# A change to a kernel

A Trainium2 kernel in Tile for eight cores. Each change is traced through the code before it is run; then its result is given, and at the end why.

## The inputs

From the reference program:

~~~python
kernel_name = 'mk_conv_attn_hybrid_d2_conv_nchw384_2a8d00'
~~~

The reference program's inputs, by name, type and shape, before any split over the cores:

~~~text
x: bfloat16 [8, 384, 32, 32]
L0_conv_qkv_w: bfloat16 [384, 1152]
L0_conv_qkv_b: bfloat16 [1152]
L0_conv_proj_w: bfloat16 [384, 384]
L0_conv_proj_b: bfloat16 [384]
L0_conv_mlp_w1: bfloat16 [2, 192]
L0_conv_mlp_b1: bfloat16 [192]
L0_conv_mlp_w2: bfloat16 [192, 8]
L0_conv_mlp_b2: bfloat16 [8]
L1_attn_qkv_w: bfloat16 [1152, 384]
L1_attn_proj_w: bfloat16 [384, 384]
L1_attn_proj_b: bfloat16 [384]
L1_ffn_W1: bfloat16 [1536, 384]
L1_ffn_b1: bfloat16 [1536]
L1_ffn_W2: bfloat16 [384, 1536]
L1_ffn_b2: bfloat16 [384]
~~~

## The kernel

This version passes the check below. Parts that the changes do not touch are left out, as marked.

~~~python
import math
from collections import deque
from contextlib import ExitStack
import numpy as np
import ml_dtypes
import concourse.bass as bass
import concourse.tile as tile
from concourse import mybir
from concourse.libnrt import PhysicalAddress
from concourse.replica_groups import get_dma_mask_from_physical, logical_to_physical_core_id
F32 = mybir.dt.float32
BF = mybir.dt.bfloat16
ALU = mybir.AluOpType
ACTF = mybir.ActivationFunctionType
AX = mybir.AxisListType
L = 128.0 - 1e-5
HOT = {(0, 1, 3), (1, 1, 2)}
BIG = 2.0**100
def input_shard_spec():
    return {"x": (("core_a", "core_b", "hbm"), None, None, None)}
def _consts():
    c = {}
    A = np.zeros((128, 3, 32), np.float32)
    AT = np.zeros((32, 3, 128), np.float32)
    for ch in range(384):
        A[ch % 128, ch // 128, ch // 12] = 1.0 / 12
        AT[ch // 12, ch // 128, ch % 128] = 1.0
    c["A"] = A.reshape(128, 96)
    c["AT"] = AT.reshape(32, 384)
    G1 = np.zeros((128, 12, 5), np.float32)
    for o in range(1535):
# ... lines 32 to 35 left out
    M = np.full((128, 2), BIG, np.float32)
    M[127, 0] = 0.0
# ... lines 38 to 43 left out
    for h in range(2):
        rows = slice(64 * h, 64 * h + 64)
        for t in range(4):
            i8[rows, t, 2 * t + h] = 1.0
            t8[2 * t + h, t, rows] = 1.0
    b = np.concatenate(
        [eye, eye - blk / 64.0, i8.reshape(128, 32), t8.reshape(128, 512), G1.reshape(128, 60), G2.reshape(128, 15)], 1
    )
    g = np.full((3, 63, 64), 31.0, np.float32)
    g[0] = np.arange(-31, 33)[None, :]
    g[1] = np.arange(-31, 32)[:, None]
    return c, b, g.reshape(3, 4032)
PE, ACT, DVE, POOL, SP = (
    mybir.EngineType.PE,
    mybir.EngineType.Activation,
    mybir.EngineType.DVE,
    mybir.EngineType.Pool,
    mybir.EngineType.SP,
)
OFF = dict(
    E=0, hid=32, xb=48, xg=54, xgr=150.25, grid=60, tabS=68, wqp=76.5, wq0=82.5, hold=32,
    w1n=132, wp1n=139, w1T=57.5, F1=48, F2=57, y1=66, t1b=66, tsq=72, xp=78,
    qT=90, kT=98, V0=106, O0=114, wp0n=122, OT0=126, t2=90, t2b=102, u=108, O1=114, tsq2=120,
    t1=132, V1=144, qk1=150.25, OT1=126, wp1T=162.25, AT=162.5, A=164, y2=132, res=144, rt2=150.25,
    f1n=6, f2n=15, ymx=26, ymn=27, gathA=30, gathB=0,
)
LIVE = {"t2", "rt2", "y1", "F2", "ymx", "ymn", "gathA", "gathB", "y2", "res"}
SAFE = dict(
    xb=0, wq0=6, wqp=13, xg=19, hid=28, grid=40, tabS=48, xgr=28, qT=34, kT=42, V0=50, E=102,
    w1n=134, wp1n=141, wp0n=143.5, A=146, AT=146.5, V1=156.25, sM=148, smb=162.375, sdg=25,
    w1T=6, wp1T=15.5, OT0=19, O0=102, t1=108, t1b=120, tsq=126, qk1=28, OT1=42, O1=48,
    t2b=102, tsq2=0, u=28, f1n=132, f2n=141, F1=6,
)
def kernel(tc: tile.TileContext, ins: dict, outs: list) -> None:
    nc = tc.nc
    out = outs[0]
    V, S, P, T = nc.vector, nc.scalar, nc.gpsimd, nc.tensor
    es = ExitStack()
    AR = es.enter_context(tc.tile_pool(name="arena", bufs=1))
    K = es.enter_context(tc.tile_pool(name="keep", bufs=1))
    W = es.enter_context(tc.tile_pool(name="work", bufs=2))
    PT = es.enter_context(tc.tile_pool(name="pt", bufs=8))
    dram = es.enter_context(tc.tile_pool(name="dram", bufs=1, space=bass.MemoryType.DRAM))
    psS = es.enter_context(tc.tile_pool(name="psS", bufs=2, space=bass.MemoryType.PSUM))
    psA = es.enter_context(tc.tile_pool(name="psA", bufs=2, space=bass.MemoryType.PSUM))
    psM = es.enter_context(tc.tile_pool(name="psM", bufs=2, space=bass.MemoryType.PSUM))
    cache, mode = {}, []
    def big(nm, shape, dt):
        key = nm if nm in LIVE or not mode else "safe_" + nm
        if key not in cache:
            cache[key] = AR.tile(shape, dt, name=key, offset=int((OFF if key == nm else SAFE)[nm] * 1024))
        return cache[key]
    def keep(shape, dt, name):
        if name not in cache:
            cache[name] = K.tile(shape, dt, name=name)
        return cache[name]
    def wf():
        return W.tile([128, 512], F32, name="wf", tag="wf", bufs=4)
    def wb():
        return W.tile([128, 512], BF, name="wb", tag="wb", bufs=8)
    def pm_():
        return psM.tile([128, 512], F32, name="pm")
    cf, cb, cg = _consts()
    def const(nm, arr, dt, eng):
        if dt == BF:
            arr = arr.astype(ml_dtypes.bfloat16)
        h = nc.inline_tensor(np.ascontiguousarray(arr))
        t = big(nm, list(arr.shape), dt) if nm in OFF else keep(list(arr.shape), dt, name="c_" + nm)
        eng.dma_start(out=t[:], in_=h[:, :])
        return t
    man = tc.manual_schedule(engines={PE, ACT, DVE, POOL})
    man.__enter__()
    rca = keep([128, 14, 8], F32, "rca")
    tbr = keep([128, 2], F32, "tbr")
    loaded = []
    def body(safe):
        w1m = keep([3, 192], BF, name="w1m")
        nc.sync.dma_start(out=w1m[0:2, :], in_=ins["L0_conv_mlp_w1"][:, :])
        grid = const("grid", cg, BF, nc.scalar)
        nc.sync.dma_start(out=w1m[2:3, :], in_=ins["L0_conv_mlp_b1"].rearrange("(o p) -> o p", o=1))
        S.preload_act_table_set("gelu_and_others")
        x = ins["x"].rearrange("o (t p) h w -> p (o t) (h w)", p=128)
        xb = big("xb", [128, 3, 1024], BF)
        nc.sync.dma_start(out=xb[:, 0, :], in_=x[:, 0, :])
        nc.sync.dma_start(out=xb[:, 1, :], in_=x[:, 1, :])
        nc.sync.dma_start(out=xb[:, 2, :], in_=x[:, 2, :])
        wq0 = big("wq0", [128, 3, 1152], BF)
        for ct in range(3):
            nc.sync.dma_start(out=wq0[:, ct, :], in_=ins["L0_conv_qkv_w"].rearrange("(t p) o -> p t o", p=128)[:, ct, :])
        cA = const("A", cf["A"], F32, nc.gpsimd)
        cAT = const("AT", cf["AT"], F32, nc.gpsimd)
        w2p = keep([128, 2, 32], BF, name="w2p")
        V.memset(w2p[:], 0.0)
        w2v = ins["L0_conv_mlp_w2"]
        nc.gpsimd.dma_start(out=w2p[:, 0, 0:8], in_=w2v[0:128, :])
        nc.gpsimd.dma_start(out=w2p[0:64, 1, 0:8], in_=w2v[128:192, :])
        nc.gpsimd.dma_start(out=w2p[64:128, 1, 0:8], in_=w2v[128:192, :])
        b2m = keep([128, 1], BF, name="b2m")
        V.memset(b2m[:], 0.0)
        for g in range(4):
            nc.gpsimd.dma_start(out=b2m[32 * g : 32 * g + 8, :], in_=ins["L0_conv_mlp_b2"].rearrange("(p o) -> p o", o=1))
        bq = keep([128, 8], BF, name="bq")
        V.memset(bq[:], 0.0)
        qkb = ins["L0_conv_qkv_b"]
        for h in range(2):
            nc.gpsimd.dma_start(
                out=bq[64 * h : 64 * h + 48, :], in_=qkb[0:768].rearrange("(j h d) -> d h j", h=2, d=48)[:, h, :]
            )
# ... lines 152 to 156 left out
        bv = keep([128, 3], BF, name="bv")
        w1n = big("w1n", [128, 9, 384], BF)
        nc.sync.dma_start(out=w1n[:], in_=ins["L1_attn_qkv_w"].rearrange("(t p) c -> p t c", p=128))
        wp0n = big("wp0n", [128, 3, 384], BF)
        nc.sync.dma_start(out=wp0n[:], in_=ins["L0_conv_proj_w"].rearrange("(t p) c -> p t c", p=128))
        nc.sync.dma_start(out=bv[:], in_=qkb[768:1152].rearrange("(t p) -> p t", p=128))
        bp0 = keep([128, 3], BF, name="bp0")
        nc.sync.dma_start(out=bp0[:], in_=ins["L0_conv_proj_b"].rearrange("(t p) -> p t", p=128))
        wp1n = big("wp1n", [128, 3, 384], BF)
        nc.sync.dma_start(out=wp1n[:], in_=ins["L1_attn_proj_w"].rearrange("(t p) c -> p t c", p=128))
        mhalf = keep([128, 4], F32, name="mhalf")
        P.memset(mhalf[:], -0.5)
        wqp = big("wqp", [128, 3, 8, 2, 64], BF)
        P.memset(wqp[:], 0.0)
        V1 = big("V1", [128, 8, 6, 65], BF)
        P.memset(V1[:, :, :, 64:65], 1.0)
        def warm(n):
            for _ in range(n):
                ps = pm_()
                T.matmul(ps[:], eye, cB[:, 288:800], start=True, stop=True)
        hid = big("hid", [128, 6 * 1008], BF)
        def hidden(k):
            ps = psS.tile([128, 2, 512], F32, name="ps")
            for q in range(2):
                if k < 4:
                    m0 = (2 * k + q) * 504
                    T.matmul(ps[:, q, 0:504], w1m[:, 0:128], grid[:, m0 : m0 + 504], start=True, stop=True)
                else:
                    for r in range(2):
                        m0 = r * 2016 + (2 * (k - 4) + q) * 504
                        T.matmul(
                            ps[64 * r : 64 * r + 64, q, 0:504], w1m[:, 128:192], grid[:, m0 : m0 + 504], start=True, stop=True
                        )
            S.activation(
                hid[:, k * 1008 : k * 1008 + 1008].rearrange("p (q n) -> p q n", q=2),
                ps[:, :, 0:504],
                ACTF.Gelu,
                scale=1.0 / 31.0,
            )
        w1rs = keep([128, 9], F32, name="w1rs")
        def rowsum(j):
            jk = wb()
            V.tensor_scalar(
                jk[:, 0:384], w1n[:, j, :], -1.0 / 384, None, op0=ALU.mult, op1=ALU.add, accum_out=w1rs[:, j : j + 1]
            )
        st = keep([128, 3, 2, 6], F32, name="st")
# ... lines 203 to 209 left out
        for k in range(5):
            hidden(k)
        pg = pm_()
        for ct in range(3):
            T.matmul(pg[0:32, 0:2], cA[:, ct * 32 : ct * 32 + 32], mv[:, ct, :], start=ct == 0, stop=False)
# ... lines 215 to 227 left out
        ps = psS.tile([128, 2, 512], F32, name="ps")
# ... lines 229 to 246 left out
        tab = cache.setdefault("tab", None) or dram.tile([8, 4032], BF, name="tab")
# ... lines 248 to 250 left out
        E = big("E", [128, 8, 2048], BF)
# ... lines 252 to 258 left out
        E4 = E[:].rearrange("p h (x u) -> p h x u", u=64)
# ... lines 260 to 273 left out
        def l0_qk(j, hf, eng="v"):
# ... lines 275 to 295 left out
        def l0_v(kt, eng="v"):
            ps = pm_()
            for ct in range(3):
                T.matmul(
                    ps[:, 0:384], xgr[:, ct, kt * 128 : kt * 128 + 128], wq0[:, ct, 768:1152], start=ct == 0, stop=ct == 2
                )
            src = ps[:, 0:384].rearrange("p (h d) -> p h d", d=48)
            if eng == "v":
                V.tensor_copy(V0[:, kt, :, 0:48], src)
            else:
                S.activation(V0[:, kt, :, 0:48], src, ACTF.Copy)
# ... lines 307 to 315 left out
        bp1f, fb1f, fb2f = vecf[:, 0:3], vecf[:, 3:15], vecf[:, 15:18]
# ... lines 317 to 319 left out
        onesf = keep([128, 128], F32, name="onesf")
        eyef = keep([128, 128], F32, name="eyef")
# ... lines 322 to 330 left out
        def late_x():
            pb = pm_()
            for ct in range(3):
                for k in range(3):
                    T.matmul(
                        pb[:, ct : ct + 1], wp0n[:, k, ct * 128 : ct * 128 + 128], bv[:, k : k + 1], start=k == 0, stop=k == 2
                    )
            V.tensor_tensor(bp0f[:], pb[:, 0:3], bp0[:], op=ALU.add)
        w1T = big("w1T", [128, 3, 1152], BF)
        wp1T = big("wp1T", [128, 3, 384], BF)
        def l1_weights():
            rs = w1rs
            for j0 in range(0, 9, 3):
                def red(j0=j0):
                    for j in range(j0, j0 + 3):
                        P.tensor_scalar(w1n[:, j, :], w1n[:, j, :], 1.0, rs[:, j : j + 1], op0=ALU.mult, op1=ALU.add)
                yield red
            for j0 in range(0, 9, 3):
                for ct in range(3):
                    def tr(j0=j0, ct=ct):
                        ps = pm_()
                        for j in range(j0, j0 + 3):
                            T.matmul(
                                ps[:, (j - j0) * 128 : (j - j0) * 128 + 128],
                                w1n[:, j, ct * 128 : ct * 128 + 128],
                                cen if j < 6 else eye,
                                start=True,
                                stop=True,
                            )
                        V.tensor_copy(w1T[:, ct, j0 * 128 : j0 * 128 + 384], ps[:, 0:384])
                    yield tr
            for ct in range(3):
                def trp(ct=ct):
                    ps = pm_()
                    for j in range(3):
                        T.matmul(
                            ps[:, j * 128 : j * 128 + 128], wp1n[:, j, ct * 128 : ct * 128 + 128], eye, start=True, stop=True
                        )
                    V.tensor_copy(wp1T[:, ct, :], ps[:, 0:384])
# ... lines 370 to 377 left out
        OT1 = big("OT1", [128, 2, 4, 384], BF)
        s0 = 48.0**-0.5
        class Block:
            def __init__(self, l, hf, p):
                self.l, self.hf, self.p = l, hf, p
                self.hs = slice(hf * 512, hf * 512 + 512)
                self.pt = {}
            def scores(self, kt, dst=None):
                k, q, o = (kT, qT, 0) if self.l == 0 else (qk1, qk1, 3)
                ps = psS.tile([128, 2, 512], F32, name="ps")
                for h in range(2):
                    r = slice(64 * h, 64 * h + 64)
                    T.matmul(
                        ps[:, h, :], k[r, o + self.p, kt * 128 : kt * 128 + 128], q[r, self.p, self.hs], start=True, stop=True
                    )
                pt = PT.tile([128, 2, 512], BF, name="pt", tag="pt", bufs=8) if dst is None else dst
                S.activation(pt[:], ps[:], ACTF.Exp, scale=s0 if self.l == 0 else 0.125)
                self.pt[kt] = pt
            def emult(self, kt, eng):
                off = 28 - 4 * kt
                pt = self.pt[kt][:].rearrange("p h (x y) -> p h x y", y=32)
                eng.tensor_tensor(
                    pt,
                    pt,
                    E4[:, 2 * self.p : 2 * self.p + 2, self.hf * 16 : self.hf * 16 + 16, off : off + 32],
                    op=ALU.mult,
                )
            def pv(self, kt, head=None):
                pt = self.pt[kt]
                if kt == 0 and head is None:
                    n = 1 if self.l == 0 else 2
                    self.acc = [psA.tile([128, 512], F32, name="acc") for r in range(n)]
                for h in range(2) if head is None else (head,):
                    for c in range(4):
                        if self.l == 0:
                            g = h * 4 + c
                            o, v = self.acc[0][:, g * 49 : g * 49 + 49], V0[:, kt, 2 * self.p + h, :]
                            first, last = g == 0, g == 7
                        else:
                            o, v = self.acc[h][:, c * 65 : c * 65 + 65], V1[:, kt, 2 * self.p + h, :]
                            first, last = c == 0, c == 3
                        T.matmul(
                            o, pt[:, h, c * 128 : c * 128 + 128], v, start=kt == 0 and first, stop=kt == 7 and last
                        )
            def exact(self):
                k, q, o = (kT, qT, 0) if self.l == 0 else (qk1, qk1, 3)
                n = 1 if self.l == 0 else 2
                self.acc = [psA.tile([128, 512], F32, name="acc") for r in range(n)]
                M, mb, dg = big("sM", [128, 512], F32), big("smb", [128, 512], F32), big("sdg", [128, 128], F32)
                def logits(kt, h):
                    ps = psS.tile([128, 2, 512], F32, name="ps")
                    r = slice(64 * h, 64 * h + 64)
                    T.matmul(
                        ps[:, 0, :],
                        k[r, o + self.p, kt * 128 : kt * 128 + 128],
                        q[r, self.p, self.hs],
                        start=True,
                        stop=True,
                    )
                    tq = wf()
                    if self.l == 0:
                        off = 28 - 4 * kt
                        V.scalar_tensor_tensor(
                            tq[:].rearrange("p (x y) -> p x y", y=32),
                            ps[:, 0, :].rearrange("p (x y) -> p x y", y=32),
                            s0,
                            E4[:, 2 * self.p + h, self.hf * 16 : self.hf * 16 + 16, off : off + 32],
                            op0=ALU.mult,
                            op1=ALU.add,
                        )
                    else:
                        V.tensor_scalar(tq[:], ps[:, 0, :], 0.125, None, op0=ALU.mult)
                    return tq
                for h in range(2):
                    for kt in range(8):
                        tq = logits(kt, h)
                        if kt == 0:
                            V.tensor_copy(M[:], tq[:])
                        else:
                            V.tensor_tensor(M[:], M[:], tq[:], op=ALU.max)
                    for c in range(4):
                        cs = slice(c * 128, c * 128 + 128)
                        ps = pm_()
                        T.transpose(ps[:, 0:128], M[:, cs], eyef[:])
                        mx = W.tile([128, 1], F32, name="mx")
                        V.tensor_reduce(mx[:], ps[:, 0:128], axis=AX.X, op=ALU.max)
                        V.tensor_scalar(dg[:], eyef[:], mx[:, 0:1], -1.0, op0=ALU.mult, op1=ALU.mult)
                        ps = pm_()
                        T.matmul(ps[:, 0:128], onesf[:], dg[:], start=True, stop=True)
                        V.tensor_copy(mb[:, cs], ps[:, 0:128])
                    for kt in range(8):
                        tq = logits(kt, h)
                        V.tensor_tensor(tq[:], tq[:], mb[:], op=ALU.add)
                        pt = PT.tile([128, 2, 512], BF, name="pt", tag="pt", bufs=8)
                        S.activation(pt[:, h, :], tq[:], ACTF.Exp)
                        self.pt[kt] = pt
                        self.pv(kt, h)
                self.finish()
            def finish(self):
                rc = rca[:, (0 if self.l == 0 else 8) + 4 * self.hf + self.p - self.l * self.hf, :]
                if self.l == 0:
                    a = self.acc[0][:, 0:392].rearrange("p (h c e) -> p h c e", h=2, e=49)
                    V.reciprocal(rc, a[:, :, :, 48])
                    V.tensor_tensor(
                        OT0[:, self.hf, :, self.p * 96 : self.p * 96 + 96].rearrange("p c (h d) -> p h c d", h=2),
                        a[:, :, :, 0:48],
                        rc.rearrange("p (h c) -> p h c", h=2).unsqueeze(3).to_broadcast([128, 2, 4, 48]),
                        op=ALU.mult,
                    )
                else:
                    for h in range(2):
                        a = self.acc[h][:, 0:260].rearrange("p (c e) -> p c e", e=65)
                        V.reciprocal(rc[:, 4 * h : 4 * h + 4], a[:, :, 64])
                        c0 = (2 * self.p + h) * 64
                        V.tensor_tensor(
                            OT1[:, self.hf, :, c0 : c0 + 64],
                            a[:, :, 0:64],
                            rc[:, 4 * h : 4 * h + 4].unsqueeze(2).to_broadcast([128, 4, 64]),
                            op=ALU.mult,
                        )
        def flip(l, hf, ct, eng="v"):
            OT, O = (OT0, O0) if l == 0 else (OT1, O1)
            ps = pm_()
            for c in range(4):
                T.matmul(
                    ps[:, c * 128 : c * 128 + 128], OT[:, hf, c, ct * 128 : ct * 128 + 128], eye, start=True, stop=True
                )
            if eng == "v":
                V.tensor_copy(O[:, ct, hf * 512 : hf * 512 + 512], ps[:])
            else:
                S.activation(O[:, ct, hf * 512 : hf * 512 + 512], ps[:], ACTF.Copy)
        chain, quick, back = deque(), deque(), []
        def drive(steps, pvs, post, rate):
            n, done, i, mul, last = len(steps), 0, 0, 0, 0
            when = {}
            while i < n or done < len(pvs) or chain or quick:
                if i < n:
                    b, kt, dst = steps[i]
# ... lines 516 to 518 left out
                for _ in range(2):
                    if done < len(pvs):
                        b, kt, lag = pvs[done]
                        if (id(b), kt) in when and when[id(b), kt] + lag <= i:
                            b.pv(kt)
                            done += 1
                            if kt == 7:
                                b.finish()
                                key = (b.l, b.hf, b.p)
                                for q, (gap, f) in enumerate(post.get(key, [])):
                                    if len(post[key]) == 1:
                                        quick.append((i + 2, f))
                                    else:
                                        chain.append((i + (0 if key in HOT else 2) if q == 0 else 0, gap, f))
                                if key == (1, 1, 2):
                                    late = [t for t in chain if t[2] in ffn_first]
                                    rest = [(0, t[1], t[2]) for t in chain if t[2] not in ffn_first]
                                    chain.clear()
                                    chain.extend(rest[:5] + [(0, 0, t[2]) for t in late] + rest[5:])
                busy = False
                while quick and quick[0][0] <= i:
                    quick.popleft()[1]()
                    busy = True
                for _ in range(rate(i)):
                    if chain and chain[0][0] <= i and last + chain[0][1] <= i:
                        chain.popleft()[2]()
                        last = i
                        busy = True
                live = [t for t in back if t[0] <= i]
                need = 0
                for j, t in enumerate(live):
                    need = max(need, -(-(j + 1) // max(1, t[1] - i)))
                if i < n and not busy and need == 0:
                    warm(1)
                for t in live[:need]:
                    t[2]()
                    back.remove(t)
                for _ in range(2):
                    if mul < i and mul < n and steps[mul][0].l == 0 and i >= 5:
                        b, kt, _ = steps[mul]
                        b.emult(kt, P if mul % 4 == 1 and (mul < 16 or 48 < mul < 58) else V)
                        when[id(b), kt] = i
                        mul += 1
                i += 1
        def l0_proj(hf, ct):
            hs = slice(hf * 512, hf * 512 + 512)
            ps = pm_()
            for k in range(3):
                T.matmul(ps[:], wp0n[:, k, ct * 128 : ct * 128 + 128], O0[:, k, hs], start=k == 0, stop=k == 2)
# ... lines 568 to 576 left out
        def l1_qk(hf, js, fast):
# ... lines 578 to 581 left out
                def mm(j=j):
                    ps = pm_()
                    for ct in range(3):
                        T.matmul(ps[:], w1T[:, ct, j * 128 : j * 128 + 128], t1b[:, ct, hs], start=ct == 0, stop=ct == 2)
                    raw, sq = wb(), wb()
                    V.tensor_copy(raw[:], ps[:])
                    if fast:
                        S.activation(sq[:], ps[:], ACTF.Square)
                    else:
                        V.tensor_tensor(sq[:], raw[:], raw[:], op=ALU.mult)
                    raws.append(raw)
                    sqs.append(sq)
                yield mm
            rt = []
            def nrm():
                r = W.tile([8, 512], BF, name="r8", bufs=2)
                rt.append(r)
                ps = pm_()
                for i in range(n):
                    T.matmul(ps[0 : 2 * n, :], i8[:, i, 0 : 2 * n], sqs[i][:], start=i == 0, stop=i == n - 1)
                ln = W.tile([8, 512], F32, name="ln8", bufs=1)
                S.activation(ln[0 : 2 * n, :], ps[0 : 2 * n, :], ACTF.Ln)
                S.activation(r[0 : 2 * n, :], ln[0 : 2 * n, :], ACTF.Exp, bias=cb63[0 : 2 * n, 0:1], scale=-0.5)
            yield nrm
            for i, j in enumerate(js):
                def ap(i=i, j=j):
                    bc = pm_()
                    T.matmul(bc[:], t8[0 : 2 * n, i, :], rt[0][0 : 2 * n, :], start=True, stop=True)
                    V.tensor_tensor(qk1[:, j, hs], raws[i][:], bc[:], op=ALU.mult)
                yield ap
        def l1_v(hf):
            rt = []
            def stats():
                r1 = W.tile([128, 4], F32, name="r1", bufs=2)
# ... lines 616 to 624 left out
                mm = W.tile([128, 4, 2], F32, name="mm")
                V.tensor_scalar(mm[:], ps[:, 0:8].rearrange("p (k q) -> p k q", q=2), 1.0 / 384, None, op0=ALU.mult)
                vr = W.tile([128, 4], F32, name="vr")
# ... lines 628 to 653 left out
        def mk(f, *a):
            return lambda: f(*a)
# ... lines 656 to 659 left out
        def l1_proj(hf, ct):
            hs = slice(hf * 512, hf * 512 + 512)
            ps = pm_()
            for p in range(3):
                T.matmul(ps[:], wp1T[:, p, ct * 128 : ct * 128 + 128], O1[:, p, hs], start=p == 0, stop=p == 2)
            V.scalar_tensor_tensor(t2[:, ct, hs], ps[:], bp1f[:, ct : ct + 1], t1[:, ct, hs], op0=ALU.add, op1=ALU.add)
            if hf == 0:
                P.tensor_copy(t2b[:, ct, hs], t2[:, ct, hs])
                V.tensor_tensor(tsq2[:, ct, hs], t2b[:, ct, hs], t2b[:, ct, hs], op=ALU.mult)
            else:
                S.activation(t2b[:, ct, hs], t2[:, ct, hs], ACTF.Copy)
                S.activation(tsq2[:, ct, hs], t2[:, ct, hs], ACTF.Square)
        def ln2(hf):
# ... lines 673 to 696 left out
            for ct in range(3):
                def b(ct=ct):
                    mn, rr = st2
                    df = wf()
                    (P if hf == 0 or ct == 2 else V).tensor_tensor(df[:], t2[:, ct, hs], mn[:], op=ALU.subtract)
                    V.tensor_tensor(u[:, ct, hs], df[:], rr[:], op=ALU.mult)
                yield b
        F1 = big("F1", [128, 3, 1536], BF)
        F2 = big("F2", [128, 12, 384], BF)
        def ffn_weights():
# ... lines 707 to 709 left out
            nc.sync.dma_start(out=f2n[:], in_=ins["L1_ffn_W2"].rearrange("(t p) c -> p t c", p=128))
            for (wn, nt, nf, G, mask, dst, cnt, nm) in (
                (f1n, 12, 384, G1, cM[:, 0:1], F1, 307 * 384, "1"),
                (f2n, 3, 1536, G2, cM[:, 1:2], F2, 76 * 1536, "2"),
            ):
                gm = keep([128, 5], F32, name="gm" + nm)
                mt = keep([128, nt], F32, name="mt" + nm)
                def mean(wn=wn, gm=gm, mt=mt, nt=nt, nf=nf, G=G):
                    ps = pm_()
                    pieces = [(k, f) for k in range(nt) for f in range(0, nf, 128)]
                    for i, (k, f) in enumerate(pieces):
                        T.matmul(
                            ps[:, 0:5],
                            wn[:, k, f : f + 128],
                            G[:, 5 * k : 5 * k + 5],
                            start=i == 0,
                            stop=i == len(pieces) - 1,
                        )
                    V.tensor_copy(gm[:], ps[:, 0:5])
                def bcast(gm=gm, mt=mt, nt=nt, G=G, cnt=cnt):
                    ps = pm_()
                    T.matmul(ps[:, 0:5], onesf[:], gm[:], start=True, stop=True)
                    gb = W.tile([128, 5], F32, name="gb")
                    V.tensor_scalar(gb[:], ps[:, 0:5], -BIG / cnt, None, op0=ALU.mult)
                    sel = W.tile([128, 60], F32, name="sel")
# ... lines 735 to 739 left out
                    )
                    V.tensor_reduce(mt[:], sel[:, 0 : 5 * nt].rearrange("p (k g) -> p k g", g=5), axis=AX.X, op=ALU.add)
                yield mean
                yield bcast
                step = max(1, nt // 4)
                for k0 in range(0, nt, step):
                    def dif(k0=k0, step=step, wn=wn, mt=mt, nt=nt, mask=mask):
                        for k in range(k0, k0 + step):
                            P.tensor_scalar(
                                wn[:, k, :],
                                wn[:, k, :],
                                mask if k == nt - 1 else BIG,
                                mt[:, k : k + 1],
                                op0=ALU.mult,
                                op1=ALU.add,
                            )
                    yield dif
                for k0 in range(0, nt, 4):
                    kn = min(4, nt - k0)
                    for c in range(nf // 128):
                        def tr(c=c, k0=k0, kn=kn, wn=wn, dst=dst):
                            ps = pm_()
                            for k in range(kn):
                                T.matmul(
                                    ps[:, k * 128 : k * 128 + 128],
                                    wn[:, k0 + k, c * 128 : c * 128 + 128],
                                    eye,
                                    start=True,
                                    stop=True,
                                )
                            V.tensor_scalar(
                                dst[:, c, k0 * 128 : (k0 + kn) * 128],
                                ps[:, 0 : kn * 128],
                                1.0,
                                -1.0,
                                op0=ALU.min,
                                op1=ALU.max,
                            )
                        yield tr
        y1 = big("y1", [128, 12, 1024], BF)
        y1m = keep([128, 26], F32, name="y1m")
        P.memset(y1m[:], 0.0)
        ymx = big("ymx", [128, 512], BF)
        ymn = big("ymn", [128, 512], BF)
        def ymset():
            P.memset(ymx[:], 0.0)
            P.memset(ymn[:], 0.0)
        def ffn1(hf, o):
            hs = slice(hf * 512, hf * 512 + 512)
            ps = pm_()
            for ct in range(3):
                T.matmul(ps[:], F1[:, ct, o * 128 : o * 128 + 128], u[:, ct, hs], start=ct == 0, stop=ct == 2)
            if hf == 0 or o % 4 == 3:
                V.tensor_scalar(
                    y1[:, o, hs],
                    ps[:],
                    fb1f[:, o : o + 1],
                    None,
                    op0=ALU.add,
                    op1=ALU.max,
                    accum_out=y1m[:, 12 * hf + o : 12 * hf + o + 1],
                )
            else:
                S.activation(y1[:, o, hs], ps[:], ACTF.Identity, bias=fb1f[:, o : o + 1])
                V.tensor_tensor(ymx[:], ymx[:], y1[:, o, hs], op=ALU.max)
            V.tensor_tensor(ymn[:], ymn[:], y1[:, o, hs], op=ALU.min)
        back.append((0, 3, mk(l0_qk, 4, 1, "s")))
        for kt in range(8):
            back.append((0, kt // 2 + 6, mk(l0_v, kt, "v" if kt % 4 == 3 else "s")))
        for p in range(1, 4):
            for j, hf in ((p, 0), (p + 4, 0), (p + 4, 1), (p, 1)):
                back.append((0, 8 * p + (4 if (j, hf) == (p + 4, 1) else 0), mk(l0_qk, j, hf, "s" if p == 1 else "v")))
        back.append((0, 33, late_x))
        for j in range(9):
            rowsum(j)
        if not safe:
            V.tensor_reduce(tbr[:, 0:1], tabS[:], axis=AX.X, op=ALU.max)
            V.tensor_reduce(tbr[:, 1:2], tabS[:], axis=AX.X, op=ALU.min)
        for f in l1_weights():
            back.append((6, 36, f))
        back.sort(key=lambda t: t[1])
        b0 = {(hf, p): Block(0, hf, p) for hf in range(2) for p in range(4)}
        b1 = {(hf, p): Block(1, hf, p) for hf in range(2) for p in range(3)}
        hold = None if safe else big("hold", [128, 8, 2, 512], BF)
        steps = [(b0[hf, p], kt, None) for hf in range(2) for p in range(4) for kt in range(8)]
        for p in range(3):
            for kt in range(4):
                steps.append((b1[0, p], kt, None if p == 0 or safe else hold[:, 4 * p - 4 + kt, :, :]))
        steps += [(b1[0, p], kt, None) for p in range(3) for kt in range(4, 8)]
        steps += [(b1[1, p], kt, None) for p in range(3) for kt in range(8)]
        pvs = [(b0[hf, p], kt, 1 if (hf, p) == (1, 3) and kt > 3 else 3 if (hf, p) != (0, 0) else 1) for hf in range(2) for p in range(4) for kt in range(8)]
        pvs += [(b1[hf, p], kt, 4 if kt < 2 else 2) for hf in range(2) for p in range(3) for kt in range(8)]
        def fl(l, hf, ct, eng="v"):
            return (1, mk(flip, l, hf, ct, eng))
        pj = {hf: [mk(l0_proj, hf, ct) for ct in range(3)] for hf in range(2)}
        a03, a14, a25 = (list(l1_qk(0, js, False)) for js in ([0, 3], [1, 4], [2, 5]))
        v0, v1 = list(l1_v(0)), list(l1_v(1))
        k1 = list(l1_qk(1, [3, 4, 5], True))
        pr = {hf: [mk(l1_proj, hf, ct) for ct in range(3)] for hf in range(2)}
        ln = {hf: list(ln2(hf)) for hf in range(2)}
        rt2 = big("rt2", [128, 3, 1024], BF)
        def early(ct):
            S.activation(
                rt2[:, ct, :].rearrange("p (y x) -> p x y", x=32), t2[:, ct, :].rearrange("p (x y) -> p x y", y=32), ACTF.Copy
            )
        flag = keep([1, 1], mybir.dt.int32, "flag")
        def vet():
            bad = keep([128, 6], F32, "bad")
            flat = rca[:].rearrange("p a b -> p (a b)")
            V.tensor_reduce(bad[:, 0:1], flat, axis=AX.X, op=ALU.max)
            V.tensor_reduce(bad[:, 1:2], flat, axis=AX.X, op=ALU.min)
            V.tensor_scalar(bad[:, 2:3], bad[:, 0:1], 1e20, None, op0=ALU.is_gt)
            V.scalar_tensor_tensor(bad[:, 3:4], bad[:, 1:2], 1e-30, bad[:, 2:3], op0=ALU.is_lt, op1=ALU.add)
            V.scalar_tensor_tensor(bad[:, 4:5], tbr[:, 0:1], 4e8, bad[:, 3:4], op0=ALU.is_gt, op1=ALU.add)
            V.scalar_tensor_tensor(bad[:, 5:6], tbr[:, 1:2], 2.5e-9, bad[:, 4:5], op0=ALU.is_lt, op1=ALU.add)
            ps = pm_()
            T.matmul(ps[0:1, 0:1], onesf[:, 0:1], bad[:, 5:6], start=True, stop=True)
            V.tensor_copy(flag[:], ps[0:1, 0:1])
        def load():
            loaded.append(nc.values_load(flag[0:1, 0:1], min_val=0, max_val=768))
# ... lines 860 to 882 left out
        def serial():
# ... lines 884 to 896 left out
                    b0[hf, p].exact()
            for hf in range(2):
                for ct in range(3):
                    flip(0, hf, ct)
                for ct in range(3):
                    l0_proj(hf, ct)
            for hf in range(2):
                for js in ([0, 3], [1, 4], [2, 5]):
                    for f in l1_qk(hf, js, False):
                        f()
                for f in l1_v(hf):
                    f()
            for hf in range(2):
                for p in range(3):
                    b1[hf, p].exact()
            ymset()
            for f in ffn_weights():
                f()
            for hf in range(2):
                for ct in range(3):
                    flip(1, hf, ct)
                for ct in range(3):
                    l1_proj(hf, ct)
                for f in ln2(hf):
                    f()
                for o in range(12):
                    ffn1(hf, o)
            for ct in range(3):
                early(ct)
        if safe:
            serial()
            return None
        q1 = list(l1_qk(1, [0, 1, 2], False))
        for k, f in enumerate(q1):
            back.append((76 + k if k < 3 else 81 if k == 3 else 80 + k, 87, f))
        back.append((74, 80, ymset))
        fw = list(ffn_weights())
        w1f, w2f = fw[: 2 + 4 + 9], fw[2 + 4 + 9 :]
        for k, f in enumerate(w1f):
            back.append((76 + 2 * k if k < 2 else 79 if k < 6 else 82 + k, 77 + 2 * k if k < 2 else 80 if k < 6 else 99, f))
        for k, f in enumerate(w2f):
            back.append((80 + 2 * k if k < 2 else 86 if k < 5 else 96, 81 + 2 * k if k < 2 else 87 if k < 5 else 111, f))
        back.sort(key=lambda t: t[1])
        drive(steps, pvs, post, lambda i: 2 if 60 <= i < 112 else 1 if i < 60 else 40)
        return t2, rt2, y1, y1m, ymx, ymn, F2, b2r, ones, onesf, eyef, warm, flag
    t2, rt2, y1, y1m, ymx, ymn, F2, b2r, ones, onesf, eyef, warm, flag = body(False)
    (unsafe,) = loaded
    with tc.If(unsafe < 1, preferred_fallthrough_block=False) as safe_so_far:
        pass
    with safe_so_far.Else():
        mode.append(True)
        body(True)
    ov = out.rearrange("b (t p) h w -> t p b (h w)", p=128)
    gathA = big("gathA", [128, 3, 3, 1024], BF)
    gathB = big("gathB", [128, 3, 4, 1024], BF)
    def gather(cc, sems, gath, src, own, ranks):
        n = len(ranks)
        for arm in tc.SwitchCoreId([POOL, SP]):
            rank = arm.logical % 8
# ... lines 956 to 985 left out
    gather(cc, cc.sems[0:3], gathA, rt2, False, (5, 6, 7))
    def gamma(mx, n, nm):
        g1 = keep([128, 1], F32, name=nm + "1")
        V.tensor_reduce(g1[:], mx[:, 0:n], axis=AX.X, op=ALU.max)
        ps = pm_()
        T.transpose(ps[0:1, 0:128], g1[:], eyef[:])
        g2 = keep([1, 4], F32, name=nm + "2")
        V.tensor_reduce(g2[:, 0:1], ps[0:1, 0:128], axis=AX.X, op=ALU.max)
        V.tensor_scalar(g2[:, 1:2], g2[:, 0:1], 1e-5, 1.0 / 128.0, op0=ALU.add, op1=ALU.mult)
        V.reciprocal(g2[:, 0:1], g2[:, 1:2])
        V.tensor_scalar(g2[:, 2:3], g2[:, 1:2], -L, None, op0=ALU.mult)
        V.tensor_scalar(g2[:, 1:2], g2[:, 1:2], L, None, op0=ALU.mult)
        ps = pm_()
        T.matmul(ps[:, 0:3], onesf[0:1, :], g2[:, 0:3], start=True, stop=True)
        g = keep([128, 3], F32, name=nm)
        V.tensor_copy(g[:], ps[:, 0:3])
        return g
    V.tensor_reduce(y1m[:, 24:25], ymx[:], axis=AX.X, op=ALU.max)
    V.tensor_reduce(y1m[:, 25:26], ymn[:], axis=AX.X, op=ALU.max, apply_absolute_value=True)
    y2p = {}
    for ct in range(2):
        tt = psS.tile([128, 2, 512], F32, name="ps")
        for hf in range(2):
            y2p[ct, hf] = tt[:, hf, :]
    for hf in range(2):
        y2p[2, hf] = psA.tile([128, 512], F32, name="acc")[:]
    for ct in range(3):
        for hf in range(2):
            T.matmul(y2p[ct, hf], b2r[:, ct * 128 : ct * 128 + 128], ones[0:1, 0:1].to_broadcast([1, 512]), start=True, stop=False)
    g1 = gamma(y1m, 26, "ga")
    warm(14)
    for o in range(12):
        V.tensor_scalar(y1[:, o, :], y1[:, o, :], g1[:, 1:2], g1[:, 2:3], op0=ALU.min, op1=ALU.max)
        S.activation(y1[:, o, :], y1[:, o, :], ACTF.Gelu, scale=g1[:, 0:1])
        for ct in range(3):
# ... lines 1021 to 1031 left out
        for hf in range(2):
# ... lines 1033 to 1038 left out
        for hf in range(2):
# ... lines 1040 to 1054 left out
~~~

## The check

Each version is built for the chip and then run in the instruction-level simulator with its race detector on. The run must end, and the outputs must be finite and agree with the reference within bounds. A version can fail by a data race, a semaphore race, a deadlock, NaN or inf, wrong values, a read of memory that it has not written, or a refusal by the build. The simulator fills memory that was never written with NaN and refuses most reads of bytes that still belong to an earlier tile. Tile gives a tile its slot at its first write; tiles of one tag take their slots in the order in which the code first writes them, while other ready work may be reordered; a deadlock over slots is found when the kernel is built. The race detector takes semaphore waits and drains, with what follows from them, as order. Queue order serves between TensorE's matmuls and transposes, except in the row-tile case below; on another engine it does not order a compute instruction's write after an earlier compute instruction's read, whatever the distance. It also counts as data races, when nothing orders them, two engines on one PSUM bank and 32-partition quadrant, reads included; two matmuls from different row tiles of one tiling mode into one bank and quadrant; and two Pool instructions in which different Q7 cores both read or both write the same 16 partitions, the cores being counted from each operand's start partition. A wait on an engine's compute instruction covers its earlier compute instructions. Most reads of SBUF or PSUM bytes last written under another tensor's name are refused, padding included.

## Change 1, to the kernel above

~~~diff
--- before.py
+++ after.py
@@ -74,6 +74,30 @@
     w1T=6, wp1T=15.5, OT0=19, O0=102, t1=108, t1b=120, tsq=126, qk1=28, OT1=42, O1=48,
     t2b=102, tsq2=0, u=28, f1n=132, f2n=141, F1=6,
 )
+class Aside:
+    def __init__(self, nc, scratch):
+        self.nc, self.scratch = nc, scratch
+    def _sbuf(self, x):
+        if not isinstance(x, bass.AP) or x.tensor.space != bass.MemoryType.PSUM:
+            return x
+        t = self._view(x)
+        self.nc.scalar.activation(t, x, ACTF.Copy)
+        return t
+    def _view(self, x):
+        t = self.scratch()[0 : x.shape[0], 0 : math.prod(x.shape[1:])]
+        return t.rearrange("p (a b) -> p a b", b=x.shape[2]) if len(x.shape) == 3 else t
+    def scalar_tensor_tensor(self, out, in0, scalar, in1, op0, op1):
+        t = self._view(in0)
+        self.tensor_scalar(t, in0, scalar, None, op0=op0)
+        self.tensor_tensor(out, t, in1, op=op1)
+    def __getattr__(self, op):
+        if op in ("bn_stats", "bn_aggr", "tensor_reduce", "reciprocal"):
+            return getattr(self.nc.vector, op)
+        def run(out, *a, **k):
+            if "accum_out" in k:
+                return getattr(self.nc.vector, op)(out, *a, **k)
+            return getattr(self.nc.gpsimd, op)(out, *(self._sbuf(x) for x in a), **k)
+        return run
 def kernel(tc: tile.TileContext, ins: dict, outs: list) -> None:
     nc = tc.nc
     out = outs[0]
@@ -117,6 +141,7 @@
     tbr = keep([128, 2], F32, "tbr")
     loaded = []
     def body(safe):
+        V = Aside(nc, wf) if safe else nc.vector
         w1m = keep([3, 192], BF, name="w1m")
         nc.sync.dma_start(out=w1m[0:2, :], in_=ins["L0_conv_mlp_w1"][:, :])
         grid = const("grid", cg, BF, nc.scalar)
@@ -423,53 +448,46 @@
                 k, q, o = (kT, qT, 0) if self.l == 0 else (qk1, qk1, 3)
                 n = 1 if self.l == 0 else 2
                 self.acc = [psA.tile([128, 512], F32, name="acc") for r in range(n)]
-                M, mb, dg = big("sM", [128, 512], F32), big("smb", [128, 512], F32), big("sdg", [128, 128], F32)
-                def logits(kt, h):
-                    ps = psS.tile([128, 2, 512], F32, name="ps")
+                M, mb, dg = (big(nm, [128, w], F32) for nm, w in (("sM", 512), ("smb", 512), ("sdg", 128)))
+                lg = y1[:].rearrange("p o n -> p (o n)").bitcast(F32)
+                for h in range(2):
                     r = slice(64 * h, 64 * h + 64)
-                    T.matmul(
-                        ps[:, 0, :],
-                        k[r, o + self.p, kt * 128 : kt * 128 + 128],
-                        q[r, self.p, self.hs],
-                        start=True,
-                        stop=True,
-                    )
-                    tq = wf()
-                    if self.l == 0:
-                        off = 28 - 4 * kt
-                        V.scalar_tensor_tensor(
-                            tq[:].rearrange("p (x y) -> p x y", y=32),
-                            ps[:, 0, :].rearrange("p (x y) -> p x y", y=32),
-                            s0,
-                            E4[:, 2 * self.p + h, self.hf * 16 : self.hf * 16 + 16, off : off + 32],
-                            op0=ALU.mult,
-                            op1=ALU.add,
+                    for kt in range(8):
+                        ps = psS.tile([128, 2, 512], F32, name="ps")
+                        T.matmul(
+                            ps[:, 0, :],
+                            k[r, o + self.p, kt * 128 : kt * 128 + 128],
+                            q[r, self.p, self.hs],
+                            start=True,
+                            stop=True,
                         )
-                    else:
-                        V.tensor_scalar(tq[:], ps[:, 0, :], 0.125, None, op0=ALU.mult)
-                    return tq
-                for h in range(2):
+                        tq = lg[:, kt * 512 : kt * 512 + 512]
+                        S.activation(tq, ps[:, 0, :], ACTF.Copy, scale=s0 if self.l == 0 else 0.125)
+                        if self.l == 0:
+                            off = 28 - 4 * kt
+                            tv = tq.rearrange("p (x y) -> p x y", y=32)
+                            P.tensor_tensor(
+                                tv,
+                                tv,
+                                E4[:, 2 * self.p + h, self.hf * 16 : self.hf * 16 + 16, off : off + 32],
+                                op=ALU.add,
+                            )
+                    nc.vector.tensor_reduce(M[:], lg[:, 0:4096].rearrange("p (k q) -> p q k", q=512), axis=AX.X, op=ALU.max)
+                    ps = pm_()
+                    for c in range(4):
+                        T.transpose(ps[:, c * 128 : c * 128 + 128], M[:, c * 128 : c * 128 + 128], eyef[:])
+                    mx = W.tile([128, 4], F32, name="mx")
+                    nc.vector.tensor_reduce(mx[:], ps[:].rearrange("p (c q) -> p c q", q=128), axis=AX.X, op=ALU.max)
+                    ps = pm_()
+                    for c in range(4):
+                        P.tensor_scalar(dg[:], eyef[:], mx[:, c : c + 1], -1.0, op0=ALU.mult, op1=ALU.mult)
+                        T.matmul(ps[:, c * 128 : c * 128 + 128], onesf[:], dg[:], start=True, stop=True)
+                    S.activation(mb[:], ps[:], ACTF.Copy)
                     for kt in range(8):
-                        tq = logits(kt, h)
-                        if kt == 0:
-                            V.tensor_copy(M[:], tq[:])
-                        else:
-                            V.tensor_tensor(M[:], M[:], tq[:], op=ALU.max)
-                    for c in range(4):
-                        cs = slice(c * 128, c * 128 + 128)
-                        ps = pm_()
-                        T.transpose(ps[:, 0:128], M[:, cs], eyef[:])
-                        mx = W.tile([128, 1], F32, name="mx")
-                        V.tensor_reduce(mx[:], ps[:, 0:128], axis=AX.X, op=ALU.max)
-                        V.tensor_scalar(dg[:], eyef[:], mx[:, 0:1], -1.0, op0=ALU.mult, op1=ALU.mult)
-                        ps = pm_()
-                        T.matmul(ps[:, 0:128], onesf[:], dg[:], start=True, stop=True)
-                        V.tensor_copy(mb[:, cs], ps[:, 0:128])
-                    for kt in range(8):
-                        tq = logits(kt, h)
-                        V.tensor_tensor(tq[:], tq[:], mb[:], op=ALU.add)
+                        tq = lg[:, kt * 512 : kt * 512 + 512]
+                        P.tensor_tensor(tq, tq, mb[:], op=ALU.add)
                         pt = PT.tile([128, 2, 512], BF, name="pt", tag="pt", bufs=8)
-                        S.activation(pt[:, h, :], tq[:], ACTF.Exp)
+                        S.activation(pt[:, h, :], tq, ACTF.Exp)
                         self.pt[kt] = pt
                         self.pv(kt, h)
                 self.finish()
@@ -789,6 +807,9 @@
             ps = pm_()
             for ct in range(3):
                 T.matmul(ps[:], F1[:, ct, o * 128 : o * 128 + 128], u[:, ct, hs], start=ct == 0, stop=ct == 2)
+            if safe:
+                S.activation(y1[:, o, hs], ps[:], ACTF.Identity, bias=fb1f[:, o : o + 1])
+                return
             if hf == 0 or o % 4 == 3:
                 V.tensor_scalar(
                     y1[:, o, hs],
@@ -921,6 +942,13 @@
                     f()
                 for o in range(12):
                     ffn1(hf, o)
+            nc.vector.tensor_reduce(
+                y1m[:, 0:1],
+                y1[:].rearrange("p o n -> p (o n)"),
+                axis=AX.X,
+                op=ALU.max,
+                apply_absolute_value=True,
+            )
             for ct in range(3):
                 early(ct)
         if safe:
~~~

### Trace

1. Hunks in order.
 - New class `Aside`: sends Vector calls to Pool, and PSUM inputs go through an ACT copy into a `wf` scratch tile (tag `wf`, 4 slots of 2 KiB).
 - `body`: local `V = Aside(nc, wf) if safe else nc.vector`.
 - `exact`: logits kept in `lg`, the `y1` bytes viewed as F32; one reduce for `M`; four transposes in one `pm` bank; `mx` becomes [128,4]; four diagonal matmuls in one `pm` bank; `mb` from ACT; the adds on Pool.
 - `ffn1`: in safe mode ACT writes `y1` and returns.
 - `serial`: one absolute-max reduce of `y1` into `y1m[:, 0:1]`.

2. Scope of `V`. The assignment makes `V` local to `body`, and nested functions close over it. `body(False)` gets `nc.vector`, so the fast path, `vet` included, issues as before. `gamma` and the tail use the kernel's own `V`. `wf` is defined before `body`. Only the Else branch changes.

3. Can Pool meet PSUM, which it cannot access? `run` maps every positional input through `_sbuf`, and PSUM inputs become `activation(t, x, ACTF.Copy)` into SBUF. Outputs are not mapped, but every printed `V` output in `body` is SBUF (`w1T`, `O`, `OT0`, `F1`, `raw`, `gm`). PSUM reads by `reciprocal` and `tensor_reduce` stay on DVE. `accum_out` calls stay there too; the printed one is `rowsum`, reading SBUF. Closed for the printed calls.

4. Does each scratch view fit 512 columns? `V.tensor_copy(w1T[...], ps[:, 0:384])`: 384. `flip`: 512. `l0_v`: [128,8,48] gives 384, rearranged with b=48 to [128,8,48]. `l1_proj` scalar_tensor_tensor: 512. FFN `tr`: at most 512. `finish` with l=1: [128,4,64] gives 256. All fit.

5. `finish` with l=0 passes `a[:, :, :, 0:48]`, shape [128,2,4,48]. `_view` computes 384 columns and has no four-dimensional branch, so `t` stays [128,384]. ACT copies 384 elements in order h,c,d; Pool then reads `t` flat beside a four-dimensional output and broadcast. The stream order is identical, so values are right if the builder compares element counts. Would it refuse the ranks? The existing `V.reciprocal(rc, a[:, :, :, 48])` pairs [128,8] with [128,2,4], so one builder call accepts unequal ranks. That does not prove it for `activation` and Pool `tensor_tensor`. The Trainium skill does not say. This stays a risk of H.

6. Slots of `wf`. `scalar_tensor_tensor` in `l1_proj` takes t and, inside `tensor_scalar`, one copy of `ps`: first writes are the copy, then t. The copy's last reader is the Pool tensor_scalar, t's the tensor_tensor just after. Two live. `df` in `ln2` adds one. Tiles held in the unprinted parts of `ln2` and `stats` are left out; no printed line exceeds four.

7. Bytes of `lg`. `y1` is 12·1024·2 = 24576 bytes, at 66 to 90 KiB. The bitcast gives 6144 F32; kt=0 uses 0:512, kt=3 1536:2048, kt=7 3584:4096. In bounds. `y1` is in LIVE, so the name and tile are the same in both modes. SAFE neighbours during attention: `V0` 50 to about 56, `O1` 48 to 54, `F2` 57 to 66, `t2` 90 to 102, `E` 102 to 134. None overlaps. `tabS` has its shape left out. `y1` is bound before `serial()` calls `exact`.

8. Values of `exact`, l=0. ACT writes s0·logit, Pool adds the `E4` slice [128,16,32] to `tv` [128,16,32]: same sum as before. The reduce view "p q k" is [128,512,8] over eight written blocks, giving `M` [128,512]. Writers precede it on ACT and Pool; the dependencies are cross-engine and Tile emits the waits.

9. PSUM in `exact`. Four fp32 transposes and then four `start=True` matmuls each fill disjoint 128 columns of one bank. The skill's PSUM page says `first_mm` clears bits, not data, and nothing accumulates here, so earlier columns survive. All 512 columns are written before the reduce or the ACT copy reads them. `dg` is rewritten by Pool for c=1,2,3 after the matmul read it; that is a write after read on a tracked tile, so a wait is emitted.

10. Maximum orientation: the transpose puts q on partitions, `mx[:, c]` is the max over keys, and ones times diag(-mx) broadcasts -mx over all partitions. `mb` is right. `P.tensor_tensor(tq, tq, mb[:])` precedes Exp, and the next h overwrites `lg` only after those reads. `pt` half h is written and `pv(kt, h)` reads only that half. `acc` keeps start at g=0 for l=0 and at c=0 of each head for l=1.

11. Pool ordering. The skill's GPSIMD page warns that successive Pool instructions are no barrier between cores. Here `tv`, `tq`, `mb` and `dg` all start at partition 0 with 128 rows, so the same core owns the same rows; tracked dependencies cover the rest. Both inputs of each printed pair start at partition 0.

12. `ffn1` and `y1m`. The early return leaves `ymx` and `ymn` at the zeros `ymset` wrote. Columns 1 to 23 of `y1m` hold the memset zeros; column 0 takes max|y1| after all 24 ffn1 calls filled `y1`. The tail adds columns 24 and 25 = 0. The max over 26 is max|y|, as the former max and |min| gave, apart from bf16 rounding. Pool's memset and the DVE write share a tracked tile.

13. The `mx` tile grows by 12 bytes per partition, and no other tile grows.

14. Weighing. No printed line gives a race, a stale read or a wrong value. The riskiest new access is the logits in `y1`'s bytes, closed by the offsets in step 7 and by every `ffn1` write coming after the last `exact`. What remains is the rank mismatch of step 5, with the reciprocal pairing as evidence for acceptance, and Pool operations in unprinted lines. The forecast is a pass, with a build refusal as the main alternative.

Verdict before the run: it passes the check (chance of passing: 62 in 100).

### Result

The version passed the check.

## Why change 1 passed

A near version deadlocked:

~~~text
concourse.bass_interp.DeadlockException: Deadlock detected!
Tile ps_3598 (needed by I-3599, InstMatmult from kernel.py::456) is waiting for a slot of tag 'ps' (without tag= or offset=, a tile's tag is its name) of pool 'psS' (bufs=2); all of that tag's slots are held by ps_3590, ps_3594.
Tile safe_sL_3586 (needed by I-3592, InstActivation from kernel.py::464) is waiting for a slot of tag 'offset=67584 bytes=16384 bufs=1 align_bytes=32' of pool 'arena' (bufs=1); live tiles on the bytes of that tag's free slots: y1_365.
[cut]
~~~

From that version to this one:

~~~diff
--- before.py
+++ after.py
@@ -71,5 +71,5 @@
 SAFE = dict(
     xb=0, wq0=6, wqp=13, xg=19, hid=28, grid=40, tabS=48, xgr=28, qT=34, kT=42, V0=50, E=102,
-    w1n=134, wp1n=141, wp0n=143.5, A=146, AT=146.5, V1=156.25, sL=66, sM=148, smb=162.375, sdg=25,
+    w1n=134, wp1n=141, wp0n=143.5, A=146, AT=146.5, V1=156.25, sM=148, smb=162.375, sdg=25,
     w1T=6, wp1T=15.5, OT0=19, O0=102, t1=108, t1b=120, tsq=126, qk1=28, OT1=42, O1=48,
     t2b=102, tsq2=0, u=28, f1n=132, f2n=141, F1=6,
@@ -449,5 +449,6 @@
                 n = 1 if self.l == 0 else 2
                 self.acc = [psA.tile([128, 512], F32, name="acc") for r in range(n)]
-                lg, M, mb, dg = (big(nm, [128, w], F32) for nm, w in (("sL", 4096), ("sM", 512), ("smb", 512), ("sdg", 128)))
+                M, mb, dg = (big(nm, [128, w], F32) for nm, w in (("sM", 512), ("smb", 512), ("sdg", 128)))
+                lg = y1[:].rearrange("p o n -> p (o n)").bitcast(F32)
                 for h in range(2):
                     r = slice(64 * h, 64 * h + 64)
@@ -472,5 +473,5 @@
                                 op=ALU.add,
                             )
-                    nc.vector.tensor_reduce(M[:], lg[:].rearrange("p (k q) -> p q k", q=512), axis=AX.X, op=ALU.max)
+                    nc.vector.tensor_reduce(M[:], lg[:, 0:4096].rearrange("p (k q) -> p q k", q=512), axis=AX.X, op=ALU.max)
                     ps = pm_()
                     for c in range(4):
~~~

`exact` needs 8 blocks of 512 F32 logits, 16384 bytes, in the safe arm. The easiest place to break is where those bytes come from. The arena gives bytes by offset, and `y1` lies at 66 KiB (67584) for 24576 bytes. It is in `LIVE`, so `big` hands both modes the same tile, and it has readers after the join (the `V.tensor_scalar(y1[:, o, :], ...)` loop). Its range therefore cannot be given up inside the Else arm.

The near version asked for a new tile there, `sL=66`. Its message says so: `safe_sL_3586` waits for offset=67584 bytes=16384, and the live tile on those bytes is `y1_365`. The activation that would write `safe_sL` cannot go, so the `ps` tiles it drains stay held, and `ps_3598` waits on both `psS` slots. The second wait follows from the first.

Here `lg = y1[:].rearrange("p o n -> p (o n)").bitcast(F32)` takes no slot: it is the same tile under the same name, 6144 F32 wide, and `lg[:, 0:4096]` stays inside. The safe arm writes all 24 `ffn1` slices of `y1` after the last `exact`, so no logits reach the reader. The deciding rule, that a tile cannot take bytes of a live one, comes from the message.

On a chip. No chip run of this version is shown, and a pass in the simulator leaves that open.

The trace in hindsight. The forecast was right. Step 7 decided it: `lg` is `y1`'s own tile, in `LIVE`, 6144 F32 with 4096 used; step 14 adds that `ffn1` writes come later. The trace stressed overlap and bounds, and did not say that a fresh tile at 66 KiB could never get its slot.

One clause of step 3 is false: "`accum_out` calls stay there too; the printed one is `rowsum`". `ffn1` prints a second, `accum_out=y1m[:, 12 * hf + o : 12 * hf + o + 1]`, which the early return skips in safe mode.

Step 5's doubt, unequal ranks in `finish`, is settled for the build by the pass. Step 6 leaned on left-out lines of `ln2` and `stats`; the build found no slot cycle. `tabS`, left open in step 7, gave no fault either.

To carry over. When a branch borrows arena bytes of a tile that is read after the join, check whether it takes a new tile at that offset, which must wait for the live one, or a view of the live tile itself, and that every borrowed byte is rewritten before the later read.
